# Masked convolution adapter, shifted-window attention and convolutional feed-forward over image batches

A Trainium2 kernel in raw Bass, and a series of changes to it. Each change is traced through the code, then its result is given.

`layer0`, `attention` and `feed_forward` run in turn and pass their results through DRAM scratch tensors such as `x1s`, `x2s` and `ys`. In `attention`, 128 chunks of seven image rows for two images go through LayerNorm, query, key and value products, softmax, projection, residual and a second LayerNorm. SP moves data, PE multiplies into PSUM, ACT evacuates banks and evaluates table functions, Vector adds biases and reduces, and Pool expands keys and takes over some elementwise steps. Each engine runs its own program, with neighbouring chunks overlapped inside one `body`. Counting semaphores order the engines: a wait in a chunk's work names the count that that chunk's producer reaches.

## The inputs

The reference program's inputs, by name, type and shape:

~~~text
x: float32 [32, 56, 56, 48]
L0_conv_W1: float32 [16, 48]
L0_conv_b1: float32 [16]
L0_conv_W2: float32 [16, 16]
L0_conv_b2: float32 [16]
L0_conv_mask_token: float32 [8, 16]
L0_conv_Wh: float32 [2304, 16]
L0_conv_bh: float32 [2304]
L0_conv_Wd: float32 [16, 48]
L0_conv_bd: float32 [16]
L0_conv_Wu: float32 [48, 16]
L0_conv_bu: float32 [48]
L1_conv_ln1_g: float32 [48]
L1_conv_ln1_b: float32 [48]
L1_conv_w_qkv: float32 [48, 144]
L1_conv_b_qkv: float32 [144]
L1_conv_bias_table: float32 [169, 6]
L1_conv_w_proj: float32 [48, 48]
L1_conv_b_proj: float32 [48]
L1_conv_ln2_g: float32 [48]
L1_conv_ln2_b: float32 [48]
L1_conv_w_ffn1: float32 [3, 3, 48, 192]
L1_conv_bn1_scale: float32 [192]
L1_conv_bn1_shift: float32 [192]
L1_conv_w_ffn2: float32 [1, 1, 192, 48]
L1_conv_bn2_scale: float32 [48]
L1_conv_bn2_shift: float32 [48]
~~~

## The kernel

This version passes the check below. Parts that the changes do not touch are left out, as marked.

~~~python
from contextlib import ExitStack
import numpy as np
import concourse.bass as bass
from concourse import mybir
F32 = mybir.dt.float32
F32R = mybir.dt.float32r
ALU = mybir.AluOpType
ACT = mybir.ActivationFunctionType
AX = mybir.AxisListType
B, H, W, C = 32, 56, 56, 48
D, M = 16, 8
WS, SHIFT, HEADS = 7, 3, 6
HD = C // HEADS
HID = 4 * C
N = WS * WS
NWC = W // WS
HW = H * W
SCALE = 0.17677669529663687
EPS = 1e-3
TAPS = 9
GI = 128 // D
PAIRS = GI // 2
GROUPS = B // GI
# ... lines 24 to 27 left out
FIRST = 2
STORES = 5
BO = 64
PP = BO + C
T2 = WS * W
RC = H // WS
CHUNKS = RC * B // 2
QP = BO + N
VW = 2 * HD + 2
HN = HEADS * N
DUOS = NWC // 2
YW = W + 2
TY = WS * YW
XP = W + SHIFT
# ... lines 42 to 73 left out
def layer0(nc, x, pack, x1s):
    ctx = ExitStack()
    with ctx:
        def sb(name, shape, dtype=F32):
            return ctx.enter_context(nc.sbuf_tensor(name, shape, dtype))
        def sem(name):
            return ctx.enter_context(nc.semaphore(name))
# ... lines 81 to 103 left out
        ps = [ctx.enter_context(nc.psum_tensor(f"pa{i}", [128, 512], F32)) for i in range(8)]
# ... lines 105 to 119 left out
        def w(name):
            return PACK1.at(cw, name)
# ... lines 122 to 127 left out
        def _(sp):
            sp.dma_start(cw[:, :], pack).then_inc(weights_in, 16)
            def load(k, g):
                for part, signal in ((slice(0, FIRST * T1), x_in[k]), (slice(FIRST * T1, HW), x_rest_in[k])):
                    for p in range(PAIRS):
                        sp.dma_start(xt[k][:, p, part], x[bass.ds((g * PAIRS + p) * P1, P1), part]).then_inc(signal, 16)
            def store(k, g):
                wrap = SHIFT * W
                for start, end, chunks in ((0, 3, 3), (3, 5, 5), (5, RC - 1, C1)):
                    sp.wait_ge(x1_done, (g * C1 + chunks) * PAIRS + 1)
                    for p in range(PAIRS):
                        pair = g * PAIRS + p
                        sp.dma_start(x1s[start:end, pair, :, :].rearrange("n c t -> c n t"),
                                     xt[k][:, p, wrap + start * T2:wrap + end * T2].rearrange(
                                         "c (n t) -> c n t", n=end - start)).then_inc(x_out[k], 16)
                        if start == 0:
                            sp.dma_start(x1s[RC - 1, pair, :, T2 - wrap:T2], xt[k][:, p, 0:wrap]).then_inc(x_out[k], 16)
                        if end == RC - 1:
                            sp.dma_start(x1s[RC - 1, pair, :, 0:T2 - wrap], xt[k][:, p, wrap + end * T2:HW]).then_inc(x_out[k], 16)
            for k in range(2):
                load(k, k)
            for g in range(GROUPS):
                k = g % 2
                store(k, g)
                if g + 2 < GROUPS:
                    sp.wait_ge(x_out[k], (g // 2 + 1) * PAIRS * STORES * 16)
                    load(k, g + 2)
            for k in range(2):
                sp.wait_ge(x_out[k], GROUPS // 2 * PAIRS * STORES * 16)
        @block.gpsimd
        def _(pool):
            pool.memset(down_hi[:, :, :].bitcast(F32), 0.0)
            pool.memset(down_lo[:, :, :].bitcast(F32), 0.0).then_inc(pad_zero, 1)
            pool.wait_ge(pad_zero, 1)
            with pool.Fori(0, GROUPS) as g:
                for c in range(C1):
                    inner = (slice(None), slice(1 + c * R1, 1 + (c + 1) * R1), slice(1, 1 + W))
                    pool.wait_ge(down_hi_set, g * C1 + c + 1)
                    pool.tensor_tensor(down_lo[inner], mid[:, c % 2, :].rearrange("q (r n) -> q r n", r=R1), down_hi[inner],
                                       ALU.subtract).then_inc(down_split, 1)
                for c in range(C1):
                    pool.wait_ge(conv_hi_set, g * C1 + c + 1)
                    pool.tensor_tensor(conv_lo[:, c % 2, :], mid[:, c % 2, :], conv_hi[:, c % 2, :],
                                       ALU.subtract).then_inc(conv_split, 1)
        @block.tensor
        def _(pe):
            pe.wait_ge(weights_in, 16)
            pe.wait_ge(wu_set, 1)
            with pe.Fori(0, GROUPS // 2) as gg:
                for k in range(2):
                    g = gg * 2 + k
                    pe.wait_ge(x_in[k], gg * (PAIRS * 16) + PAIRS * 16)
                    for c in range(C1 + 2):
# ... lines 181 to 192 left out
                        if 1 <= c <= C1:
# ... lines 194 to 196 left out
                            pe.matmul(ps[4 + (c - 1) % 2][:, 0:T1], w("w2"), hidden[:, (c - 1) % 2, :],
                                      start=True, stop=True).then_inc(w2_done, 1)
                        if c >= 2:
                            pe.wait_ge(feat_done, g * C1 + c - 1)
                            if c >= 4:
                                pe.wait_ge(logit_done, g * C1 + c - 3)
                            pe.matmul(ps[6 + c % 2][0:GI * M, 0:T1], w("mt"), feat[:, cols(c - 2)],
                                      start=True, stop=True).then_inc(mt_done, 1)
                    pe.wait_ge(msel_done, g + 1)
                    for c in range(C1):
                        if c >= 2:
                            pe.wait_ge(part_done, g * C1 + c - 1)
                        pe.matmul(ps[6 + c % 2][:, 0:T1], msel[:, :], mask[:, cols(c)],
                                  start=True, stop=True).then_inc(msum_done, 1)
                    pe.wait_ge(mdiag_done, g + 1)
                    pe.matmul(ps[4][:, 0:GI], w("same_k"), mdiag[:, :], start=True, stop=True).then_inc(rep_done, 1)
                    pe.wait_ge(mrep_done, 2 * g + 2)
                    for s in range(2):
                        pe.matmul(ps[5][:, 0:TAPS * D], mrep[:, s, :, :].rearrange("q i c -> q (i c)"), wh[:, s, :],
                                  start=s == 0, stop=False)
                    pe.matmul(ps[5][:, 0:TAPS * D], w("spread_ci"), w("bh"), start=False, stop=True).then_inc(cw_done, 1)
                    pe.wait_ge(cwt_hi_set, g + 1)
                    pe.wait_ge(down_split, g * C1 + C1)
# ... lines 220 to 242 left out
        def _(act):
            act.wait_ge(weights_in, 16)
            act.wait_ge(pad_zero, 1)
            with act.Fori(0, GROUPS // 2) as gg:
                for k in range(2):
                    g = gg * 2 + k
                    for c in range(C1 + 1):
                        if c < C1:
                            if c >= 2:
                                act.wait_ge(down_split, g * C1 + c - 1)
                            for q in range(2):
                                act.wait_ge(in_mm, (g * C1 + c) * 2 + q + 1)
                                for i in range(2):
                                    rows = slice(64 * q + 32 * i, 64 * q + 32 * i + 32)
                                    ins = act.activation(mid[rows, c % 2, :], ps[2 * (c % 2) + q][64 * i + 32:64 * i + 64, 0:T1],
                                                         ACT.Gelu_apprx_sigmoid, bias=w("bd")[rows, :])
                                ins.then_inc(down_done, 1)
                            act.wait_ge(down_done, (g * C1 + c) * 2 + 2)
                            act.activation(down_hi[:, 1 + c * R1:1 + (c + 1) * R1, 1:1 + W],
                                           mid[:, c % 2, :].rearrange("q (r n) -> q r n", r=R1), ACT.Copy).then_inc(down_hi_set, 1)
                        if c >= 1:
                            act.wait_ge(w2_done, g * C1 + c)
                            act.activation(feat[:, cols(c - 1)], ps[4 + (c - 1) % 2][:, 0:T1], ACT.Identity,
                                           bias=w("b2")).then_inc(feat_done, 1)
                    act.wait_ge(nmax_done, g + 1)
                    act.activation(mask[:, :], mask[:, :], ACT.Exp, bias=nmax[:, :],
                                   accum_out=lsum[:, :]).then_inc(exp_done, 1)
                    for c in range(C1):
                        act.wait_ge(conv_done, g * C1 + c + 1)
                        if c >= 2:
                            act.wait_ge(up_done, (g * C1 + c - 1) * PAIRS)
                        act.activation(mid[:, c % 2, :], ps[c % 2][:, 0:T1], ACT.Gelu_apprx_sigmoid).then_inc(gelu_done, 1)
                        act.wait_ge(gelu_done, g * C1 + c + 1)
                        act.activation(conv_hi[:, c % 2, :], mid[:, c % 2, :], ACT.Copy).then_inc(conv_hi_set, 1)
        @block.vector
        def _(dve):
# ... lines 279 to 281 left out
            dve.wait_ge(wu_hi_set, 1)
            dve.tensor_tensor(wu_lo[:, :], w("wu"), wu_hi[:, :], ALU.subtract).then_inc(wu_set, 1)
            with dve.Fori(0, GROUPS // 2) as gg:
                for k in range(2):
                    g = gg * 2 + k
                    for c in range(C1 + 2):
                        if c < C1:
                            if c >= 2:
                                dve.wait_ge(w2_done, g * C1 + c - 1)
                            for q in range(2):
                                dve.wait_ge(down_done, (g * C1 + c) * 2 + q + 1)
                                for i in range(2):
                                    rows = slice(64 * q + 32 * i, 64 * q + 32 * i + 32)
                                    ins = dve.tensor_scalar(hidden[rows, c % 2, :], ps[2 * (c % 2) + q][64 * i:64 * i + 32, 0:T1],
                                                            w("b1")[rows, :], 0.0, op0=ALU.add, op1=ALU.max)
                                ins.then_inc(relu_done, 1)
                        if c >= 2:
                            dve.wait_ge(mt_done, g * C1 + c - 1)
# ... lines 300 to 329 left out
                    dve.wait_ge(cw_hi_set, g + 1)
                    dve.tensor_tensor(cw_lo[:, :, :], conv_weights, cw_hi[:, :, :], ALU.subtract).then_inc(cw_lo_set, 1)
                    image = w("image")
                    for i in range(GI):
                        ins = dve.tensor_scalar(cwt_hi[:, :, i, :], cw_hi[:, :, :], image[:, i:i + 1], None, op0=ALU.mult)
                    ins.then_inc(cwt_hi_set, 1)
                    dve.wait_ge(cw_lo_set, g + 1)
                    for i in range(GI):
                        ins = dve.tensor_scalar(cwt_lo[:, :, i, :], cw_lo[:, :, :], image[:, i:i + 1], None, op0=ALU.mult)
                    ins.then_inc(cwt_set, 1)
                    for c in range(C1):
                        for p in range(PAIRS):
# ... lines 342 to 345 left out
def attention(nc, x1s, pack, x2s, ys):
    ctx = ExitStack()
    with ctx:
        def sb(name, shape, dtype=F32):
            return ctx.enter_context(nc.sbuf_tensor(name, shape, dtype))
        def sem(name):
            return ctx.enter_context(nc.semaphore(name))
        cw = sb("cw2", [128, PACK2.width])
        wqs, wks, wvs = sb("wqs", [PP, PP]), sb("wks", [PP, PP]), sb("wvs", [PP, 2 * C])
        bqs, bks, bvs, bps = sb("bqs", [PP, 1]), sb("bks", [PP, 1]), sb("bvs", [PP, 1]), sb("bps", [PP, 1])
        bias = sb("bias", [2 * N, 2, 2, HN])
        xin = [sb(f"xin{a}", [PP, WS, XP]) for a in range(2)]
        xres = [sb(f"xres{a}", [PP, WS, W]) for a in range(2)]
        xc = sb("xc", [PP, T2])
        sq = sb("sq", [PP, T2])
        lnv = sb("lnv", [PP, T2])
        rstd = sb("rstd", [PP, T2])
        h = sb("h", [PP, NWC, 2, N])
        ks = sb("ks", [PP, NWC, N])
        qbd = [sb(f"qbd{a}", [PP, NWC, 2 * N]) for a in range(2)]
        kex = [sb(f"kex{a}", [PP, NWC, HEADS, N]) for a in range(2)]
        vs = [sb(f"vs{a}", [2 * N, NWC * 2 * (HEADS // 2), VW]) for a in range(2)]
        s_sb = [sb(f"s{i}", [2 * N, 2, HN]) for i in range(2)]
        mx = [sb(f"mx{i}", [2 * N, 2, HEADS]) for i in range(2)]
        pt = [sb(f"pt{d}", [2 * N, 2, HEADS // 2, 2, N]) for d in range(DUOS)]
# ... lines 371 to 375 left out
        y = [sb(f"y{a}", [PP, WS, YW]) for a in range(2)]
        ps_s = [ctx.enter_context(nc.psum_tensor(f"ps_s{i}", [128, 512], F32)) for i in range(3)]
        ps_t = ctx.enter_context(nc.psum_tensor("ps_t", [128, 2, 512], F32))
        ps_o = ctx.enter_context(nc.psum_tensor("ps_o", [128, 512], F32))
        ps_m = [ctx.enter_context(nc.psum_tensor(f"ps_m{i}", [128, 512], F32)) for i in range(2)]
        weights_in, xin_zeroed, zeroed, vones_set = sem("at_weights_in"), sem("xin_zeroed"), sem("at_zeroed"), sem("vones_set")
        o_rows_set = sem("o_rows_set")
        folded, bias_mm, biases, bp_mm, tables, pad_set = (
            sem("folded"), sem("bias_mm"), sem("biases"), sem("bp_mm"), sem("tables"), sem("pad_set"))
        x_in = [sem(f"at_x_in{a}") for a in range(2)]
        x2_out = [sem(f"x2_out{a}") for a in range(2)]
        y_out = [sem(f"y_out{a}") for a in range(2)]
        xres_in = [sem(f"xres_in{a}") for a in range(2)]
        wrapped = sem("wrapped")
        center_mm, xc_copied, squared, var_mm, ln_done, rstd_done, h_done, h_twice = (
            sem("center_mm"), sem("xc_copied"), sem("squared"), sem("var_mm"), sem("ln_done"), sem("rstd_done"), sem("h_done"),
            sem("h_twice"))
        q_mm, q_set, k_mm, k_set, v_mm, v_set, kex_set = (
            sem("q_mm"), sem("q_set"), sem("k_mm"), sem("k_set"), sem("v_mm"), sem("v_set"), sem("kex_set"))
# ... lines 395 to 402 left out
        def w(name):
            return PACK2.at(cw, name)
# ... lines 405 to 416 left out
        def at_edges(n):
            if isinstance(n, int):
                return n >= 2, n >= 1, n + 1 < CHUNKS, n + 2 < CHUNKS
            return True, True, True, True
# ... lines 421 to 426 left out
        def _(sp):
            sp.dma_start(cw[:, :], pack).then_inc(weights_in, 16)
            def load(n, a):
                for i in range(2):
                    sp.dma_start(xin[a][BO * i:BO * i + C, :, 0:W],
                                 x1s[n, C * i:C * i + C, :].rearrange("c (r n) -> c r n", r=WS)).then_inc(x_in[a], 16)
            def store(n, a):
                sp.wait_ge(x2_set, n + 1)
                sp.wait_ge(y_set, n + 1)
                for i in range(2):
                    sp.dma_start(x2s[n, C * i:C * i + C, :].rearrange("c (r n) -> c r n", r=WS),
                                 xo[a][BO * i:BO * i + C, :, :]).then_inc(x2_out[a], 16)
                    sp.dma_start(ys[n, C * i:C * i + C, :].rearrange("c (r n) -> c r n", r=WS),
                                 y[a][BO * i:BO * i + C, :, :]).then_inc(y_out[a], 16)
            def load_ahead(n, a):
                sp.wait_ge(center_mm, n + 1)
                load(n + 2, a)
            def load_residual(n, a):
                if at_edges(n)[0]:
                    sp.wait_ge(x2_set, n - 1)
                for i in range(2):
                    sp.dma_start(xres[a][BO * i:BO * i + C, :, :],
                                 x1s[n, C * i:C * i + C, :].rearrange("c (r n) -> c r n", r=WS)).then_inc(xres_in[a], 16)
            sp.wait_ge(xin_zeroed, 1)
            load(0, 0)
            load(1, 1)
            sp.wait_ge(zeroed, 1)
            for n in range(2):
                load_residual(n, n)
            for n in range(2):
                load_ahead(n, n)
            with sp.Fori(1, CHUNKS // 2 - 1) as m:
                for a in range(2):
                    load_ahead(m * 2 + a, a)
                    load_residual(m * 2 + a, a)
                    store(m * 2 + a - 2, a)
            for n in range(CHUNKS - 2, CHUNKS):
                load_residual(n, n % 2)
                store(n - 2, n % 2)
            for n in range(CHUNKS - 2, CHUNKS):
                store(n, n % 2)
            for a in range(2):
                sp.wait_ge(x2_out[a], CHUNKS // 2 * 32)
                sp.wait_ge(y_out[a], CHUNKS // 2 * 32)
        @block.gpsimd
        def _(pool):
            for a in range(2):
                ins = pool.memset(xin[a][:, :, :], 0.0)
            ins.then_inc(xin_zeroed, 1)
            for a in range(2):
                pool.memset(qbd[a][:, :, :], 0.0)
                pool.memset(xres[a][:, :, :], 0.0)
                ins = pool.memset(y[a][:, :, :], 0.0)
            ins.then_inc(zeroed, 1)
            pool.wait_ge(weights_in, 16)
            for a in range(2):
                ins = pool.tensor_copy(vs[a][:, :, 2 * HD:VW],
                                       w("couple").unsqueeze(1).to_broadcast([2 * N, NWC * 2 * (HEADS // 2), 2]))
            ins.then_inc(vones_set, 1)
            def before_twice(n):
                pool.wait_ge(h_done, n + 1)
                if at_edges(n)[1]:
                    pool.wait_ge(v_mm, n * 2)
            def twice():
                pool.tensor_copy(h[:, :, 1, :], h[:, :, 0, :]).then_inc(h_twice, 1)
            def shift(n):
                pool.wait_ge(max_done, n * DUOS + 2)
                pool.tensor_tensor(by_head(s_sb[1]), by_head(s_sb[1]),
                                   mx[1][:, :, :].rearrange("q w h -> q (w h)").unsqueeze(2).to_broadcast([2 * N, 2 * HEADS, N]),
                                   ALU.subtract).then_inc(pool_shifted, 1)
            def keys(n, a):
                pool.wait_ge(k_set, n + 1)
                if at_edges(n)[0]:
                    pool.wait_ge(s_mm, n * NWC - NWC)
                for win in range(NWC):
                    pool.tensor_tensor(kex[a][:, win, :, :],
                                       ks[:, win, :].unsqueeze(1).to_broadcast([PP, HEADS, N]),
                                       w("head").unsqueeze(2).to_broadcast([PP, HEADS, N]), ALU.mult).then_inc(kex_set, 1)
            def normalize2(n, m, a):
                pool.wait_ge(rstd2_done, n + 1)
                if at_edges(n)[0]:
                    pool.wait_ge(y_out[a], m * 32)
                pool.tensor_tensor(y[a][:, :, 1:1 + W], xc2[:, :].rearrange("c (r n) -> c r n", r=WS),
                                   rstd2[:, :].rearrange("c (r n) -> c r n", r=WS), ALU.mult).then_inc(ymul_done, 1)
            def body(n, m, a, low):
                before2, before, after, after2 = at_edges(n)
                shift(n)
                if after:
                    before_twice(n + 1)
                if before2:
                    normalize2(n - 2, m - 1, a)
                if after:
                    twice()
                    keys(n + 1, 1 - a)
            before_twice(0)
            twice()
            keys(0, 0)
            body.engine = pool
            each_chunk(body)
            last = CHUNKS // 2 - 1
            normalize2(CHUNKS - 2, last, 0)
            normalize2(CHUNKS - 1, last, 1)
        @block.tensor
        def _(pe):
            pe.wait_ge(weights_in, 16)
            for i, name in enumerate(("wq", "wk", "wvd")):
                mm = pe.matmul(ps_m[0][0:PP, i:i + 1], w(name), w("be1"), start=True, stop=True)
            mm.then_inc(bias_mm, 1)
            pe.wait_ge(biases, 3)
            pe.matmul(ps_m[0][0:PP, 3:4], w("wp"), bvs[:, :], start=True, stop=True).then_inc(bp_mm, 1)
            pe.wait_ge(pad_set, 1)
            pe.wait_ge(folded, 3)
            def scores(n, d, a):
                if d == 0:
                    pe.wait_ge(q_set, n * 2 + 2)
                pe.wait_ge(kex_set, n * NWC + 2 * d + 2)
                for win in (2 * d, 2 * d + 1):
                    if win >= 3:
                        pe.wait_ge(s_biased, n * NWC + win - 2)
                    elif at_edges(n)[1]:
                        pe.wait_ge(s_biased, n * NWC + (-1, 0, -2)[win])
                    pe.matmul(ps_s[win % 3][0:2 * N, 0:HN], qbd[a][:, win, :],
                              kex[a][:, win, :, :].rearrange("c h k -> c (h k)"), start=True, stop=True).then_inc(s_mm, 1)
            def transposes(n, d):
                t = n * DUOS + d
# ... lines 552 to 573 left out
            def outputs(n, a):
                pe.wait_ge(o_set, n * 2 + 2)
                if at_edges(n + 1)[2]:
                    pe.wait_ge(v_set, n * 2 + 5)
                for win in range(NWC):
                    for img in range(2):
                        mm = pe.matmul(ps_m[1][BO * img:BO * img + C, win * N:(win + 1) * N], on[a][:, win, :],
                                       w("pick")[:, img * N:(img + 1) * N], start=True, stop=True)
                mm.then_inc(ot_mm, 1)
            def misc(bank, lhs, rhs, signal):
                pe.matmul(ps_m[bank][0:PP, 0:T2], lhs, rhs, start=True, stop=True).then_inc(signal, 1)
            def center(n, a):
                pe.wait_ge(wrapped, n + 1)
                misc(0, w("center"), xin[a][:, :, SHIFT:XP], center_mm)
            def variance(n):
                pe.wait_ge(squared, n + 1)
                misc(0, w("sum"), sq[:, :], var_mm)
            def queries(n):
                pe.wait_ge(h_done, n + 1)
                misc(1, wqs[:, :], h[:, :, 0, :], q_mm)
            def keys(n):
                misc(0, wks[:, :], h[:, :, 0, :], k_mm)
            def value_rows(n, half):
                if half == 0:
                    pe.wait_ge(h_twice, n + 1)
                    pe.wait_ge(q_set, n * 2 + 2)
                else:
                    pe.wait_ge(k_set, n + 1)
                for i in range(4):
                    win = 4 * half + i
                    mm = pe.matmul(ps_m[1 - half][0:2 * N, i * 2 * C:(i + 1) * 2 * C],
                                   h[:, win, :, :].rearrange("c i k -> c (i k)"), wvs[:, :], start=True, stop=True)
                mm.then_inc(v_mm, 1)
            def project(n):
                pe.wait_ge(ot_set, n + 1)
                misc(1, w("wp"), ot[:, :, :], proj_mm)
            def center2(n, a):
                pe.wait_ge(x2_set, n + 1)
                misc(1, w("center"), xo[a][:, :, :], center2_mm)
            def variance2(n):
                pe.wait_ge(squared2, n + 1)
                misc(1, w("sum"), sq2[:, :], var2_mm)
            def body(n, m, a, low):
                before2, before, after, _ = at_edges(n)
                scores(n, 0, a)
                pe.wait_ge(v_set, n * 2 + 2)
                if after:
                    center(n + 1, 1 - a)
                if before:
                    transposes(n - 1, 3)
                if before2:
                    center2(n - 2, a)
                scores(n, 1, a)
                if before:
                    values(n - 1, 1, 1 - a)
                if after:
                    variance(n + 1)
                transposes(n, 0)
                scores(n, 2, a)
                if before2:
                    variance2(n - 2)
                    pe.wait_ge(ln2_done, n - 1)
                if after:
                    pe.wait_ge(ln_done, n + 2)
                    queries(n + 1)
                transposes(n, 1)
                scores(n, 3, a)
                if after:
                    keys(n + 1)
                    value_rows(n + 1, 0)
                values(n, 0, a)
                if before:
                    outputs(n - 1, 1 - a)
                if after:
                    value_rows(n + 1, 1)
                transposes(n, 2)
                if before:
                    project(n - 1)
            pe.wait_ge(biases, 4)
            pe.wait_ge(o_rows_set, 1)
            center(0, 0)
            variance(0)
            queries(0)
            pe.wait_ge(ln_done, 1)
            keys(0)
            pe.wait_ge(vones_set, 1)
            value_rows(0, 0)
            value_rows(0, 1)
            body.engine = pe
# ... lines 663 to 674 left out
        def _(act):
            act.preload_act_table_set("natural_log_exp_and_others")
            def wrap(n, m, a):
                act.wait_ge(x_in[a], m * 32 + 32)
                act.activation(xin[a][:, :, W:XP], xin[a][:, :, 0:SHIFT], ACT.Copy).then_inc(wrapped, 1)
            def centered(n):
                act.wait_ge(center_mm, n + 1)
                if at_edges(n)[1]:
                    act.wait_ge(h_done, n)
                act.activation(xc[:, :], ps_m[0][0:PP, 0:T2], ACT.Copy).then_inc(xc_copied, 1)
            def squares():
                act.activation(sq[:, :], ps_m[0][0:PP, 0:T2], ACT.Square).then_inc(squared, 1)
            def ln(n):
                act.wait_ge(var_mm, n + 1)
                act.activation(lnv[:, :], ps_m[0][0:PP, 0:T2], ACT.Ln, bias=w("eps"), scale=1 / C).then_inc(ln_done, 1)
            def rsqrt(n):
                act.wait_ge(ln_done, n + 1)
                act.activation(rstd[:, :], lnv[:, :], ACT.Exp, scale=-0.5).then_inc(rstd_done, 1)
            def queries(n, a):
                act.wait_ge(q_mm, n + 1)
                if at_edges(n)[0]:
                    act.wait_ge(s_mm, n * NWC - NWC)
                for i in range(2):
                    rows = slice(BO * i, BO * i + C)
                    act.activation(qbd[a][rows, :, i * N:(i + 1) * N], ps_m[1][rows, 0:T2].rearrange("c (w k) -> c w k", w=NWC),
                                   ACT.Identity, bias=bqs[rows, :]).then_inc(q_set, 1)
            def keys(n):
                act.wait_ge(k_mm, n + 1)
                if at_edges(n)[1]:
                    act.wait_ge(kex_set, n * NWC)
                act.activation(ks[:, :, :], ps_m[0][0:PP, 0:T2].rearrange("c (w k) -> c w k", w=NWC),
                               ACT.Identity, bias=bks[:, :]).then_inc(k_set, 1)
            def outputs(n):
                act.wait_ge(ot_mm, n + 1)
                if at_edges(n)[1]:
                    act.wait_ge(proj_mm, n)
                act.activation(ot[:, :, :].rearrange("c r (w k) -> c w r k", w=NWC),
                               ps_m[1][0:PP, 0:T2].rearrange("c (w r k) -> c w r k", w=NWC, r=WS), ACT.Copy).then_inc(ot_set, 1)
            def exps(n, d):
                if d == 1:
# ... lines 715 to 721 left out
                if at_edges(n)[1]:
                    act.wait_ge(pv_mm, n * 2 + d // 2 - 1)
                act.activation(pt[d][:, :, :, :, :].rearrange("q w j i n -> q w (j i n)"), ps_t[0:2 * N, :, 0:HN],
                               ACT.Copy).then_inc(pt_set, 1)
            def centered2(n):
                act.wait_ge(center2_mm, n + 1)
                if at_edges(n)[1]:
                    act.wait_ge(ymul_done, n)
                act.activation(xc2[:, :], ps_m[1][0:PP, 0:T2], ACT.Copy).then_inc(xc2_copied, 1)
                act.activation(sq2[:, :], ps_m[1][0:PP, 0:T2], ACT.Square).then_inc(squared2, 1)
            def ln2(n):
                act.wait_ge(var2_mm, n + 1)
                act.activation(lnv2[:, :], ps_m[1][0:PP, 0:T2], ACT.Ln, bias=w("eps"), scale=1 / C).then_inc(ln2_done, 1)
            def rsqrt2(n):
                act.wait_ge(ln2_done, n + 1)
                if at_edges(n)[1]:
                    act.wait_ge(ymul_done, n)
                act.activation(rstd2[:, :], lnv2[:, :], ACT.Exp, scale=-0.5).then_inc(rstd2_done, 1)
            def y_affine(n, a):
                act.wait_ge(ymul_done, n + 1)
                act.activation(y[a][:, :, 1:1 + W], y[a][:, :, 1:1 + W], ACT.Identity, bias=w("be2"),
                               scale=w("g2")).then_inc(y_set, 1)
            def body(n, m, a, low):
                before2, before, after, after2 = at_edges(n)
                if before:
                    transposed(n - 1, 2)
                    exps(n - 1, 3)
                if after:
                    centered(n + 1)
                if before:
                    transposed(n - 1, 3)
                if after:
                    squares()
                exps(n, 0)
                if before2:
                    centered2(n - 2)
                if after:
                    ln(n + 1)
                transposed(n, 0)
                if after:
                    rsqrt(n + 1)
                if before2:
                    ln2(n - 2)
                exps(n, 1)
                if before2:
                    rsqrt2(n - 2)
                if after:
                    queries(n + 1, 1 - a)
                transposed(n, 1)
                exps(n, 2)
                if before2:
                    y_affine(n - 2, a)
                if after:
                    keys(n + 1)
                if after2:
                    wrap(n + 2, m + 1, a)
                if before:
                    outputs(n - 1)
            act.wait_ge(weights_in, 16)
            act.wait_ge(zeroed, 1)
            act.wait_ge(xin_zeroed, 1)
            wrap(0, 0, 0)
            wrap(1, 0, 1)
            centered(0)
            squares()
            ln(0)
            rsqrt(0)
            queries(0, 0)
            keys(0)
# ... lines 791 to 798 left out
            rsqrt2(n - 1)
            outputs(n)
            y_affine(n - 1, 0)
            centered2(n)
            ln2(n)
            rsqrt2(n)
            y_affine(n, 1)
        @block.vector
        def _(dve):
            dve.memset(ps_o[BO // 2:BO, :], 1.0).then_inc(o_rows_set, 1)
            dve.wait_ge(weights_in, 16)
            dve.tensor_scalar(wqs[:, :], w("wq"), w("g1"), SCALE, op0=ALU.mult, op1=ALU.mult).then_inc(folded, 1)
            dve.tensor_scalar(wks[:, :], w("wk"), w("g1"), None, op0=ALU.mult).then_inc(folded, 1)
            dve.tensor_scalar(wvs[:, :], w("wv"), w("g1"), None, op0=ALU.mult).then_inc(folded, 1)
            masked = w("masked").rearrange("q (s k) -> q s k", s=4)
            for s in range(4):
                dve.tensor_tensor(bias[:, s // 2, s % 2, :].rearrange("q (h k) -> q h k", h=HEADS),
                                  w("rel").rearrange("q (h k) -> q h k", h=HEADS),
                                  masked[:, s, :].unsqueeze(1).to_broadcast([2 * N, HEADS, N]), ALU.add).then_inc(tables, 1)
            dve.wait_ge(bias_mm, 1)
            dve.tensor_scalar(bqs[:, :], ps_m[0][0:PP, 0:1], w("bq"), SCALE, op0=ALU.add, op1=ALU.mult).then_inc(biases, 1)
            dve.tensor_scalar(bks[:, :], ps_m[0][0:PP, 1:2], w("bk"), None, op0=ALU.add).then_inc(biases, 1)
            dve.tensor_scalar(bvs[:, :], ps_m[0][0:PP, 2:3], w("bv"), None, op0=ALU.add).then_inc(biases, 1)
            dve.wait_ge(bp_mm, 1)
            dve.tensor_scalar(bps[:, :], ps_m[0][0:PP, 3:4], w("bp"), None, op0=ALU.add).then_inc(biases, 1)
            dve.wait_ge(biases, 4)
            dve.wait_ge(tables, 4)
            dve.wait_ge(zeroed, 1)
            dve.engine_nop().then_inc(pad_set, 1)
            def add_tables(n, d, low):
                t = n * DUOS + d
                i = d % 2
                for k in range(2):
                    win = 2 * d + k
                    dve.wait_ge(s_mm, n * NWC + win + 1)
                    if k == 0 and (not isinstance(n, int) or t >= 2):
                        dve.wait_ge(t_mm, t - 1)
                    dve.tensor_tensor(s_sb[i][:, k, :], ps_s[win % 3][0:2 * N, 0:HN],
                                      bias[:, low, int(win == NWC - 1), :], ALU.add).then_inc(s_biased, 1)
            def shift(n, d):
# ... lines 839 to 849 left out
                dve.tensor_tensor(s4, s4, mxi.unsqueeze(2).to_broadcast([2 * N, 2 * HEADS, N]),
                                  ALU.subtract).then_inc(shifted, 1)
            def normalize(n):
                dve.wait_ge(rstd_done, n + 1)
# ... lines 854 to 889 left out
            def body(n, m, a, low):
                before2, before, after, _ = at_edges(n)
                for d in range(2):
                    add_tables(n, d, low)
                    shift(n, d)
                if before:
                    outputs(n - 1, 1, 1 - a)
                if after:
                    normalize(n + 1)
                add_tables(n, 2, low)
                shift(n, 2)
                add_tables(n, 3, low)
                if after:
                    value_rows(n + 1, 0, 1 - a)
                shift(n, 3)
                outputs(n, 0, a)
                if after:
                    value_rows(n + 1, 1, 1 - a)
                if before:
                    residual(n - 1, m - 1 + a, 1 - a)
# ... lines 910 to 918 left out
def feed_forward(nc, x2s, ys, pack, out):
    ctx = ExitStack()
    with ctx:
        def sb(name, shape, dtype=F32):
            return ctx.enter_context(nc.sbuf_tensor(name, shape, dtype))
        def sem(name):
            return ctx.enter_context(nc.semaphore(name))
# ... lines 926 to 941 left out
        ps_h = [ctx.enter_context(nc.psum_tensor(f"ps_h{i}", [128, 512], F32)) for i in range(slots)]
        ps_f = [ctx.enter_context(nc.psum_tensor(f"ps_f{i}", [128, 512], F32)) for i in range(2)]
# ... lines 944 to 952 left out
        Y_DMAS, X_DMAS = 9, 3
        def w(name):
            return PACK3.at(cw, name)
# ... lines 956 to 959 left out
        def _(sp):
            sp.dma_start(cw[:, :], pack).then_inc(weights_in, 16)
            def load_rows(pair, a, tile, first, channels, shift, move, signal):
                count = channels.stop - channels.start
                src = ys[:, pair, a * C + channels.start:a * C + channels.stop, :]
                mid = (RC - 1) * WS
                to = (SHIFT + 1 - shift) * YW - move
                sp.dma_start(tile[first:first + count, to:to + mid * YW].rearrange("c (n t) -> c n t", n=RC - 1),
                             src[0:RC - 1, :, :].rearrange("n c t -> c n t")).then_inc(signal, 16)
                low = H - SHIFT - mid - (1 if shift == 0 else 0)
                to += mid * YW
                sp.dma_start(tile[first:first + count, to:to + low * YW], src[RC - 1, :, 0:low * YW]).then_inc(signal, 16)
                skip = 1 if shift == 2 else 0
                start = (H - SHIFT - mid + skip) * YW + move
                size = (SHIFT - skip) * YW - move
                to = (skip + 1 - shift) * YW
                sp.dma_start(tile[first:first + count, to:to + size], src[RC - 1, :, start:start + size]).then_inc(signal, 16)
            def load_ya(pair, a):
                load_rows(pair, a, ya, 0, slice(0, C), 0, 0, ya_in)
# ... lines 979 to 983 left out
            def load_x(pair, a):
                src = x2s[:, pair, a * C:(a + 1) * C, :]
                mid, edge = (RC - 1) * T2, SHIFT * W
                sp.dma_start(xr[a][:, edge:edge + mid].rearrange("c (n t) -> c n t", n=RC - 1),
                             src[0:RC - 1, :, :].rearrange("n c t -> c n t")).then_inc(x2_in[a], 16)
                sp.dma_start(xr[a][:, edge + mid:HW], src[RC - 1, :, 0:T2 - edge]).then_inc(x2_in[a], 16)
                sp.dma_start(xr[a][:, 0:edge], src[RC - 1, :, T2 - edge:T2]).then_inc(x2_in[a], 16)
            sp.wait_ge(ya_zeroed, 1)
            load_ya(0, 0)
# ... lines 993 to 1015 left out
        def _(pool):
            for row in (0, H - 1):
                ins = pool.memset(ya[:, row * YW:(row + 1) * YW], 0.0)
            ins.then_inc(ya_zeroed, 1)
            def images(m):
                for U in range(4 * C1):
                    pool.wait_ge(hid_hi_set, m * (4 * C1) + U + 1)
                    pool.tensor_tensor(hid_lo[:, U % slots, :], hid[:, U % slots, :], hid_hi[:, U % slots, :],
                                       ALU.subtract).then_inc(hid_lo_set, 1)
            with pool.Fori(0, B // 2) as m:
                images(m)
        @block.tensor
        def _(pe):
            def convolve(bank, a, c, k):
                rows = slice(c * R1, (c + 1) * R1)
                hidden = slice(k * half, (k + 1) * half)
# ... lines 1032 to 1038 left out
                pe.matmul(ps_h[bank][0:half, 0:T1], wb_lo[:, hidden], pixels(yb_sp[a][:, :], 0),
                          start=False, stop=True).then_inc(h_mm, 1)
            def feed_back(t, T):
                pe.wait_ge(hid_lo_set, 2 * t + 2)
# ... lines 1043 to 1050 left out
            def images(m):
                for a in range(2):
# ... lines 1053 to 1057 left out
                    for c in range(C1):
                        if start and c == first_rows // R1:
                            pe.wait_ge(y_lo_set, 2)
                        T = a * C1 + c
# ... lines 1062 to 1074 left out
        def _(act):
            def images(m):
                for U in range(4 * C1):
                    u = m * (4 * C1) + U
                    act.wait_ge(h_mm, u + 1)
                    if not isinstance(m, int) or u >= slots:
                        act.wait_ge(f_mm, m * (2 * C1) + (U - slots) // 2 + 1)
                    act.activation(hid[:, U % slots, :], ps_h[U % slots][0:half, 0:T1], ACT.Gelu,
                                   bias=w("t1")[:, U % 2:U % 2 + 1], scale=w("s1")[:, U % 2:U % 2 + 1]).then_inc(gelu_done, 1)
                    act.wait_ge(gelu_done, u + 1)
                    act.activation(hid_hi[:, U % slots, :], hid[:, U % slots, :], ACT.Copy).then_inc(hid_hi_set, 1)
            act.wait_ge(weights_in, 16)
            images(0)
            with act.Fori(1, B // 2) as m:
                images(m)
        @block.vector
        def _(dve):
# ... lines 1092 to 1097 left out
            dve.wait_ge(w_hi_set, 3)
            dve.tensor_tensor(wf_lo[:, :], w("wf2"), wf_hi[:, :], ALU.subtract).then_inc(w_lo_set, 1)
            dve.tensor_tensor(wa_lo[:, :], w("wa"), wa_hi[:, :], ALU.subtract).then_inc(w_lo_set, 1)
            dve.tensor_tensor(wb_lo[:, :], w("wb"), wb_hi[:, :], ALU.subtract).then_inc(w_lo_set, 1)
            def split_hi_a(a, px, signal):
                return dve.tensor_copy(ya_hi[a][:, px], ya[:, px]).then_inc(signal, 1)
            def split_hi_b(a, px, signal):
                return dve.tensor_copy(yb_sp[a][0:BO, px], yb[:, px]).then_inc(signal, 1)
            def split_lo_a(a, px, signal):
                return dve.tensor_tensor(ya_lo[a][:, px], ya[:, px], ya_hi[a][:, px], ALU.subtract).then_inc(signal, 1)
            def split_lo_b(a, px, signal):
                return dve.tensor_tensor(yb_sp[a][BO:PP, px], yb[0:C, px], yb_sp[a][0:C, px], ALU.subtract).then_inc(signal, 1)
            def split(image, a, step, px=slice(0, H * YW)):
                if step == 0:
# ... lines 1112 to 1153 left out
def program(nc, x, pack1, pack2, pack3, out):
    scratch = (RC, B // 2, 2 * C, T2)
    x1s = nc.dram_tensor("x1_chunks", scratch, F32, kind="Internal").ap()
    x2s = nc.dram_tensor("x2_chunks", scratch, F32, kind="Internal").ap()
    ys = nc.dram_tensor("y_chunks", (RC, B // 2, 2 * C, TY), F32, kind="Internal").ap()
# ... lines 1159 to 1163 left out
def packed_layer0(W1, b1, W2, b2, mask_token, Wh, bh, Wd, bd, Wu, bu):
# ... lines 1165 to 1181 left out
    spread = np.tile(np.eye(D, dtype=np.float32), (1, GI))
    return PACK1.filled({
        "w1d": w1d, "w2": w2, "mt": mt, "wh": wh, "bh": bht, "wu": wu,
        "b1": np.tile(b1, GI), "b2": np.tile(b2, GI), "bd": np.tile(bd, GI), "bu": np.tile(bu, 2),
# ... lines 1186 to 1236 left out
def kernel(x, **weights):
# ... lines 1238 to 1251 left out
    aps = [nc.dram_tensor(name, v.shape, F32, kind="ExternalInput").ap() for name, v in arrays.items()]
    out = nc.dram_tensor("out", (B, C, HW), F32, kind="ExternalOutput").ap()
# ... lines 1254 to 1257 left out
~~~

## The check

Each version is built for the chip and then run in the instruction-level simulator with its race detector on. The run must end, and the outputs must be finite and agree with the reference within bounds. A version can fail by a data race (a PSUM bank conflict among them), a semaphore race, a deadlock, NaN or inf, wrong values, a read of memory that it has not written, or a refusal by the build. The simulator fills memory that was never written with NaN and refuses most reads of bytes that still belong to an earlier tile.

## Change 1, to the kernel above

~~~diff
--- before.py
+++ after.py
@@ -357,7 +357,10 @@
         xin = [sb(f"xin{a}", [PP, WS, XP]) for a in range(2)]
         xres = [sb(f"xres{a}", [PP, WS, W]) for a in range(2)]
         xc = sb("xc", [PP, T2])
+        sum_r = sb("sum_r", [PP, PP], F32R)
         sq = sb("sq", [PP, T2])
+        sq_hi, sq_lo = sb("sq_hi", [PP, T2], F32R), sb("sq_lo", [PP, T2], F32R)
+        sq2_hi, sq2_lo = sb("sq2_hi", [PP, T2], F32R), sb("sq2_lo", [PP, T2], F32R)
         lnv = sb("lnv", [PP, T2])
         rstd = sb("rstd", [PP, T2])
         h = sb("h", [PP, NWC, 2, N])
@@ -382,6 +385,8 @@
         o_rows_set = sem("o_rows_set")
         folded, bias_mm, biases, bp_mm, tables, pad_set = (
             sem("folded"), sem("bias_mm"), sem("biases"), sem("bp_mm"), sem("tables"), sem("pad_set"))
+        sum_set = sem("sum_set")
+        sq_split, sq2_split = sem("sq_split"), sem("sq2_split")
         x_in = [sem(f"at_x_in{a}") for a in range(2)]
         x2_out = [sem(f"x2_out{a}") for a in range(2)]
         y_out = [sem(f"y_out{a}") for a in range(2)]
@@ -483,6 +488,12 @@
                 ins = pool.tensor_copy(vs[a][:, :, 2 * HD:VW],
                                        w("couple").unsqueeze(1).to_broadcast([2 * N, NWC * 2 * (HEADS // 2), 2]))
             ins.then_inc(vones_set, 1)
+            def split_squares(n):
+                pool.wait_ge(squared, n + 1)
+                pool.tensor_tensor(sq_lo[:, :], sq[:, :], sq_hi[:, :], ALU.subtract).then_inc(sq_split, 1)
+            def split_squares2(n):
+                pool.wait_ge(squared2, n + 1)
+                pool.tensor_tensor(sq2_lo[:, :], sq2[:, :], sq2_hi[:, :], ALU.subtract).then_inc(sq2_split, 1)
             def before_twice(n):
                 pool.wait_ge(h_done, n + 1)
                 if at_edges(n)[1]:
@@ -510,6 +521,10 @@
                                    rstd2[:, :].rearrange("c (r n) -> c r n", r=WS), ALU.mult).then_inc(ymul_done, 1)
             def body(n, m, a, low):
                 before2, before, after, after2 = at_edges(n)
+                if after:
+                    split_squares(n + 1)
+                if before2:
+                    split_squares2(n - 2)
                 shift(n)
                 if after:
                     before_twice(n + 1)
@@ -518,13 +533,16 @@
                 if after:
                     twice()
                     keys(n + 1, 1 - a)
+            split_squares(0)
             before_twice(0)
             twice()
             keys(0, 0)
             body.engine = pool
             each_chunk(body)
             last = CHUNKS // 2 - 1
+            split_squares2(CHUNKS - 2)
             normalize2(CHUNKS - 2, last, 0)
+            split_squares2(CHUNKS - 1)
             normalize2(CHUNKS - 1, last, 1)
         @block.tensor
         def _(pe):
@@ -582,6 +600,9 @@
                 mm.then_inc(ot_mm, 1)
             def misc(bank, lhs, rhs, signal):
                 pe.matmul(ps_m[bank][0:PP, 0:T2], lhs, rhs, start=True, stop=True).then_inc(signal, 1)
+            def sum_squares(bank, hi, lo, signal):
+                pe.matmul(ps_m[bank][0:PP, 0:T2], sum_r[:, :], hi[:, :], start=True, stop=False)
+                pe.matmul(ps_m[bank][0:PP, 0:T2], sum_r[:, :], lo[:, :], start=False, stop=True).then_inc(signal, 1)
             def center(n, a):
                 pe.wait_ge(wrapped, n + 1)
                 misc(0, w("center"), xin[a][:, :, SHIFT:XP], center_mm)
@@ -611,8 +632,8 @@
                 pe.wait_ge(x2_set, n + 1)
                 misc(1, w("center"), xo[a][:, :, :], center2_mm)
             def variance2(n):
-                pe.wait_ge(squared2, n + 1)
-                misc(1, w("sum"), sq2[:, :], var2_mm)
+                pe.wait_ge(sq2_split, n + 1)
+                sum_squares(1, sq2_hi, sq2_lo, var2_mm)
             def body(n, m, a, low):
                 before2, before, after, _ = at_edges(n)
                 scores(n, 0, a)
@@ -650,6 +671,7 @@
                 if before:
                     project(n - 1)
             pe.wait_ge(biases, 4)
+            pe.wait_ge(sum_set, 1)
             pe.wait_ge(o_rows_set, 1)
             center(0, 0)
             variance(0)
@@ -683,7 +705,8 @@
                     act.wait_ge(h_done, n)
                 act.activation(xc[:, :], ps_m[0][0:PP, 0:T2], ACT.Copy).then_inc(xc_copied, 1)
             def squares():
-                act.activation(sq[:, :], ps_m[0][0:PP, 0:T2], ACT.Square).then_inc(squared, 1)
+                act.activation(sq[:, :], ps_m[0][0:PP, 0:T2], ACT.Square)
+                act.activation(sq_hi[:, :], ps_m[0][0:PP, 0:T2], ACT.Square).then_inc(squared, 1)
             def ln(n):
                 act.wait_ge(var_mm, n + 1)
                 act.activation(lnv[:, :], ps_m[0][0:PP, 0:T2], ACT.Ln, bias=w("eps"), scale=1 / C).then_inc(ln_done, 1)
@@ -728,7 +751,8 @@
                 if at_edges(n)[1]:
                     act.wait_ge(ymul_done, n)
                 act.activation(xc2[:, :], ps_m[1][0:PP, 0:T2], ACT.Copy).then_inc(xc2_copied, 1)
-                act.activation(sq2[:, :], ps_m[1][0:PP, 0:T2], ACT.Square).then_inc(squared2, 1)
+                act.activation(sq2[:, :], ps_m[1][0:PP, 0:T2], ACT.Square)
+                act.activation(sq2_hi[:, :], ps_m[1][0:PP, 0:T2], ACT.Square).then_inc(squared2, 1)
             def ln2(n):
                 act.wait_ge(var2_mm, n + 1)
                 act.activation(lnv2[:, :], ps_m[1][0:PP, 0:T2], ACT.Ln, bias=w("eps"), scale=1 / C).then_inc(ln2_done, 1)
@@ -807,6 +831,7 @@
         def _(dve):
             dve.memset(ps_o[BO // 2:BO, :], 1.0).then_inc(o_rows_set, 1)
             dve.wait_ge(weights_in, 16)
+            dve.tensor_copy(sum_r[:, :], w("sum")).then_inc(sum_set, 1)
             dve.tensor_scalar(wqs[:, :], w("wq"), w("g1"), SCALE, op0=ALU.mult, op1=ALU.mult).then_inc(folded, 1)
             dve.tensor_scalar(wks[:, :], w("wk"), w("g1"), None, op0=ALU.mult).then_inc(folded, 1)
             dve.tensor_scalar(wvs[:, :], w("wv"), w("g1"), None, op0=ALU.mult).then_inc(folded, 1)
~~~

This change adds rounded `F32R` copies and remainders of both squares, splits them on Pool, and moves `variance2` to a two-matmul `sum_squares` with `sum_r`. Two things are to be checked: whether every Pool read of `sq` and `sq_hi` finishes before `squares` overwrites them for the next chunk, and whether Pool's waits on `squared` and `squared2` ahead of `shift` close no cycle of waits.

`split_squares(n)` reads `sq` and `sq_hi`, and Pool issues it ahead of `keys` for chunk n, which raises `kex_set`. PE's `scores(n, 0, a)` waits for `kex_set` at n * 8 + 2 before PE reaches `center(n + 1, 1 - a)`, and ACT's next `squares()` follows the wait on `center_mm` at n + 2. By the Trainium skill (GPSIMD Engine Reference) each core finishes its share of one instruction before starting the next, so a completed key product means a completed subtraction. Both Pool reads end before the rewrite.

In body n Pool waits for `squared` at n + 2 and `squared2` at n - 1, then runs `shift(n)` for duo 1. ACT raises both in `squares()` and `centered2(n - 2)`, ahead of `exps(n, 1)`. PE feeds them from `center` and `center2`, ahead of `scores(n, 1, a)`, so no feeder can need duo 1's shift. `centered2(n - 2)` wants `ymul_done` at n - 2, from Pool's preceding body. After the loop, `split_squares2(CHUNKS - 1)` follows the `normalize2` that `centered2(127)` waits for. No circle closes.

Verdict: it passes the check.

Result: the version passed the check.

## Change 2, on top of change 1

~~~diff
--- before.py
+++ after.py
@@ -455,7 +455,7 @@
             sp.wait_ge(xin_zeroed, 1)
             load(0, 0)
             load(1, 1)
-            sp.wait_ge(zeroed, 1)
+            sp.wait_ge(zeroed, 2)
             for n in range(2):
                 load_residual(n, n)
             for n in range(2):
@@ -607,8 +607,8 @@
                 pe.wait_ge(wrapped, n + 1)
                 misc(0, w("center"), xin[a][:, :, SHIFT:XP], center_mm)
             def variance(n):
-                pe.wait_ge(squared, n + 1)
-                misc(0, w("sum"), sq[:, :], var_mm)
+                pe.wait_ge(sq_split, n + 1)
+                sum_squares(0, sq_hi, sq_lo, var_mm)
             def queries(n):
                 pe.wait_ge(h_done, n + 1)
                 misc(1, wqs[:, :], h[:, :, 0, :], q_mm)
@@ -802,7 +802,7 @@
                 if before:
                     outputs(n - 1)
             act.wait_ge(weights_in, 16)
-            act.wait_ge(zeroed, 1)
+            act.wait_ge(zeroed, 2)
             act.wait_ge(xin_zeroed, 1)
             wrap(0, 0, 0)
             wrap(1, 0, 1)
@@ -829,6 +829,9 @@
             y_affine(n, 1)
         @block.vector
         def _(dve):
+            for a in range(2):
+                ins = dve.memset(vs[a][:, :, :], 0.0)
+            ins.then_inc(zeroed, 1)
             dve.memset(ps_o[BO // 2:BO, :], 1.0).then_inc(o_rows_set, 1)
             dve.wait_ge(weights_in, 16)
             dve.tensor_copy(sum_r[:, :], w("sum")).then_inc(sum_set, 1)
@@ -848,7 +851,7 @@
             dve.tensor_scalar(bps[:, :], ps_m[0][0:PP, 3:4], w("bp"), None, op0=ALU.add).then_inc(biases, 1)
             dve.wait_ge(biases, 4)
             dve.wait_ge(tables, 4)
-            dve.wait_ge(zeroed, 1)
+            dve.wait_ge(zeroed, 2)
             dve.engine_nop().then_inc(pad_set, 1)
             def add_tables(n, d, low):
                 t = n * DUOS + d
~~~

This change moves `variance` to `sum_squares`, adds a Vector memset of both `vs` buffers, and raises the waits on `zeroed` to 2. Two things are to be checked: whether PE's `sq_split` wait keeps `sq_hi` and `sq_lo` stable while `sum_squares` reads them, and whether the memset of `vs[a]` is ordered against Pool's `tensor_copy` into its columns `2 * HD:VW`.

`variance(n)` waits for `sq_split` at n + 1, which Pool's `split_squares(n)` raises on writing `sq_lo`. `var_mm` rises on the second matmul of `sum_squares`, and ACT's `ln(n)` waits for n + 1 before ACT reaches the next `squares()`. Pool rewrites `sq_lo` only once `squared` is n + 2, which that later `squares()` raises. Both operands stay stable during the reads.

Vector now opens with `dve.memset(vs[a][:, :, :], 0.0)` for both buffers, covering all 18 columns of 48 slices. Pool's `tensor_copy` writes columns 16 and 17 of the same slices. Ahead of that copy Pool has its own memsets and `pool.wait_ge(weights_in, 16)`, which SP's DMA of `cw` satisfies; neither carries anything from Vector.

The memsets do raise `zeroed`, but the waits at 2 stand on SP, ACT and Vector, none on Pool. Vector and Pool therefore write `vs[0]` with no order between them, a data race. If the memset lands second, the `couple` columns become zeros, so a chip would be harmed too.

Verdict: it fails with a data race.

Result: the version failed with a data race.

~~~text
RaceCondition: Single-core race (core 0)
WRITE(vs0) without proper synchronization with prior op WRITE(vs0) which is DVE instruction #444, but this WRITE is only synchronized with DVE instructions through #443.
Prior Instruction I-4799 : DVE Memset out=[dt.float32@vs0_set:[[864, 98], [1, 864]]] mode=Const constant=0 
Current Instruction I-2513 :  PL TensorCopy wait:S[at_weights_in]>=16 out=[dt.float32@vs0_set+16:[[864, 98], [18, 48], [1, 2]]] in=[dt.float32@cw2_set+1273:[[1487, 98], [0, 48], [1, 2]]] 
~~~

## Change 3, on top of change 1

~~~diff
--- before.py
+++ after.py
@@ -607,8 +607,8 @@
                 pe.wait_ge(wrapped, n + 1)
                 misc(0, w("center"), xin[a][:, :, SHIFT:XP], center_mm)
             def variance(n):
-                pe.wait_ge(squared, n + 1)
-                misc(0, w("sum"), sq[:, :], var_mm)
+                pe.wait_ge(sq_split, n + 1)
+                sum_squares(0, sq_hi, sq_lo, var_mm)
             def queries(n):
                 pe.wait_ge(h_done, n + 1)
                 misc(1, wqs[:, :], h[:, :, 0, :], q_mm)
~~~

This change makes `variance` wait on `sq_split` and sum `sq_hi` and `sq_lo` through `sum_squares` instead of reading `sq`. Two things are to be checked: whether Pool can reach `split_squares` for each chunk without depending on the `variance` that waits for it, and whether `sq_hi` and `sq_lo` stay unmodified until both matmuls of `sum_squares` have read them.

Pool issues `split_squares(0)` before `before_twice(0)`. Its count, `squared` at 1, comes from ACT's first `squares()`, fed by PE's `center(0, 0)`; these stand before ACT's `ln(0)` and PE's `variance(0)`. In body n Pool begins with `split_squares(n + 1)`. ACT raises `squared` to n + 2 ahead of `ln(n + 1)`, using `center_mm` at n + 2, which PE raises ahead of `variance(n + 1)`. Pool's work before that point expands the keys of chunk n, one chunk back. The chain runs center, squares, split, variance and does not return. One call before the loop and 127 inside give 128 counts for 128 chunks.

`sum_squares` raises `var_mm` on its second matmul. The Trainium skill (TensorE: Matmul & The Clock Gate) has matmuls complete in program order, so that count covers both reads. `ln(n)` waits for `var_mm` at n + 1, and the `squares()` that rewrites `sq_hi` lies after it on ACT. Pool rewrites `sq_lo` only after that `squares()` has raised `squared` to n + 2. Both operands outlast their reads.

Verdict: it passes the check.

Result: the version passed the check.
